# A change to a kernel

A Trainium2 kernel in raw Bass. Each change is traced through the code before it is run; then its result is given, and at the end why.

## The inputs

From the reference program:

~~~python
kernel_name = 'mk_pixart_resid_d1_seqx_r4_71a25c'
~~~

The reference program's inputs, by name, type and shape:

~~~text
x: float32 [4, 512, 512]
ctx_2048: float32 [4, 512, 512]
itok_B_779_1933: int32 [4]
L0_ffn_gate_w: float32 [8, 512]
L0_ffn_w1: float32 [8, 512, 352]
L0_ffn_w2: float32 [8, 352, 512]
L0_ffn_w3: float32 [8, 512, 352]
L0_ffn_sw1: float32 [512, 352]
L0_ffn_sw2: float32 [352, 512]
L0_ffn_sw3: float32 [512, 352]
~~~

## The kernel

This version passes the check below. Parts that the changes do not touch are left out, as marked.

~~~python
from contextlib import ExitStack
import numpy as np
import concourse.bass as bass
from concourse import mybir
ALU = mybir.AluOpType
ACT = mybir.ActivationFunctionType
AX = mybir.AxisListType
F32 = mybir.dt.float32
F32R = mybir.dt.float32r
BF16 = mybir.dt.bfloat16
I32 = mybir.dt.int32
U32 = mybir.dt.uint32
P = 128
EPS = 1e-5
HEADS = 8
DH = 64
SCALE = 1.0 / (DH ** 0.5 * float(np.log(20)))
def spread_blocks(sp, blocks, rows, landed):
    for a in range(4):
        sp.dma_start(blocks[a * 32:(a + 1) * 32], rows[:, bass.ts(a, P)]).then_inc(landed, 16)
def turn_blocks(nc, turned, blocks):
    return nc.vector.transpose(turned.rearrange("p c (i q) -> p q c i", q=4),
                               blocks.rearrange("p q (i c) -> p q c i", c=turned.shape[1]))
def part_sum(part):
    return 32 if part == 2 else 16
def load_part(sp, weights, part, w, landed):
    f = weights["f"][part]
    if part < 2:
        sp.dma_start(f[:, :, :], w.rearrange("(p c) h -> p c h", p=P)).then_inc(landed, 16)
        return
    m = f.shape[1] - 1
    H = w.shape[0]
    sp.dma_start(f[:, 0:m, :], w[0:m * P].rearrange("(m p) n -> p m n", p=P)).then_inc(landed, 16)
    sp.dma_start(f[0:H - m * P, m, :], w[m * P:H]).then_inc(landed, 16)
def split_high(nc, weights, part, p, made):
    f, hi = weights["f"][part], weights["hi"][p][part]
    if part < 2:
        nc.scalar.activation(hi[:, :, :], f[:, :, :], ACT.Copy).then_inc(made, 1)
        return
    m, r = f.shape[1] - 1, weights["last_rows"]
    nc.scalar.activation(hi[:, 0:m, :], f[:, 0:m, :], ACT.Copy).then_inc(made, 1)
    nc.scalar.activation(hi[0:r, m, :], f[0:r, m, :], ACT.Copy).then_inc(made, 1)
def split_low(nc, weights, part, p, made, eng):
    f, hi, lo = weights["f"][part], weights["hi"][p][part], weights["lo"][p][part]
    if part < 2:
        eng.tensor_tensor(lo[:, :, :], f[:, :, :], hi[:, :, :].bitcast(F32), ALU.subtract).then_inc(made, 1)
        return
    m, r = f.shape[1] - 1, weights["last_rows"]
    eng.tensor_tensor(lo[:, 0:m, :], f[:, 0:m, :], hi[:, 0:m, :].bitcast(F32), ALU.subtract).then_inc(made, 1)
    eng.tensor_tensor(lo[0:r, m, :], f[0:r, m, :], hi[0:r, m, :].bitcast(F32), ALU.subtract).then_inc(made, 1)
def weight_pieces(weights):
    rows = weights["last_rows"]
    last = weights["f"][2].shape[1] - 1
    return [(part, c, P) for part in range(2) for c in range(weights["f"][part].shape[1])] + \
           [(2, m, rows if m == last else P) for m in range(last + 1)]
def attention_block(nc, ctx, block, sem, dims, dram, keep):
    B, C, L = dims["B"], dims["C"], dims["L"]
    NH = B * HEADS
    NT = B * C // P
    KC = L // P
    def sb(name, shape, dt=F32):
        return ctx.enter_context(nc.sbuf_tensor(name, shape, dt))
# ... lines 63 to 65 left out
    E, H = dims["E"], dims["H"]
# ... lines 67 to 69 left out
    q_f = sb("q_f", [DH, L])
    q_hi = [sb(f"q_hi{p}", [P, L], F32R) for p in range(2)]
    q_lo = [sb(f"q_lo{p}", [P, L], F32R) for p in range(2)]
    k_hl = [sb(f"k_hl{p}", [P, L], F32R) for p in range(2)]
    k_h1 = [sb(f"k_h1{p}", [P, L], F32R) for p in range(2)]
    v_t = [sb(f"v_t{p}", [P, KC, 2, DH]) for p in range(2)]
    probs = [[xt[:, :, (NT - KC) * P:NT * P], keep["x_rows"][:, :, :]],
             [sb(f"probs{p}", [P, KC, L])[:, :, :] for p in range(2)]]
    numer = sb("numer", [P, L])
    sums_t = sb("sums_t", [P, L])
    half_sum = sb("half_sum", [P, P])
    recip_col = sb("recip_col", [P, L // 32])
    recip = sb("recip", [P, L])
    attn = sb("attn", [P, L])
    x_hat = [sb(f"x_hat{p}", [P, L]) for p in range(3)]
    x_blocks = [sb(f"x_blocks{p}", [P, 4, P]) for p in range(2)]
    x_turned = sb("x_turned", [P, KC, P])
    gate_sb = sb("gate_sb", [E, L])
    neg_ident = sb("neg_ident", [P, P], F32R)
    zeros_f = sb("zeros_f", [P, L])
    stats = [sb(f"stats{p}", [P, 6]) for p in range(2)]
    mv = [sb(f"mv{p}", [P, 2]) for p in range(2)]
    rstd = sb("rstd", [P, 4])
    var_e = sb("var_e", [P, 1])
    minus_half = sb("minus_half", [P, 1])
    stats2 = sb("stats2", [P, 6])
    mv2 = sb("mv2", [P, 2])
    rstd2 = sb("rstd2", [P, 2])
    qmax = [sb(f"qmax{p}", [P, KC], F32R) for p in range(2)]
    len_i = sb("len_i", [P, B], I32)
    len_f = sb("len_f", [P, B])
    len_ln = sb("len_ln", [P, B])
    s_pair = sb("s_pair", [P, NH // 2])
    ps_max = ctx.enter_context(nc.psum_tensor("ps_max", [P, 2, L], F32))
    ps_s = ctx.enter_context(nc.psum_tensor("ps_s", [P, KC, L], F32))
    ps_o = ctx.enter_context(nc.psum_tensor("ps_o", [P, L], F32))
    ps_d = ctx.enter_context(nc.psum_tensor("ps_d", [P, L], F32))
    len_landed = sem("len_landed")
    x1_landed = [sem(f"x1_landed{g}") for g in range(NT // 2)]
    x_landed = [sem(f"head_x_landed{p}") for p in range(2)]
    k_landed = [sem(f"k_landed{p}") for p in range(2)]
    rows_landed = [sem(f"k_rows_landed{p}") for p in range(2)]
    pad_stored = sem("pad_stored")
    ident_zero = sem("ident_zero")
    ident_made = sem("ident_made")
    consts_made = sem("consts_made")
    len_cast = sem("len_cast")
    len_logged = sem("len_logged")
    scale_made = sem("scale_made")
    stats_raw = sem("stats_raw")
    stats_made = sem("stats_made")
    rstd_step = sem("rstd_step")
    rstd_both = sem("rstd_both")
    rstd_made = sem("rstd_made")
# ... lines 124 to 143 left out
    stats2_raw = sem("stats2_raw")
    stats2_made = sem("stats2_made")
    rstd2_made = sem("rstd2_made")
    xhat_made = sem("xhat_made")
    xhat_stored = sem("xhat_stored")
    blocks_landed = sem("xhat_blocks_landed")
# ... lines 150 to 158 left out
    last_stored = sem("last_stored")
    pool_passed, act_passed, dve_passed, sp_passed = (sem(f"{e}_passed") for e in ("pool", "act", "dve", "sp"))
    x_rows = dram["x"].rearrange("b (h d) l -> (b h) d l", d=DH)
    c_rows = dram["ctx"].rearrange("b (h d) l -> (b h) d l", d=DH)
# ... lines 163 to 165 left out
    pieces = weight_pieces(weights)
    def within(i, p, ahead=0):
        return not isinstance(i, int) or 0 <= 2 * i + p + ahead < NH
    @block.sync
    def _(sp):
        def load(i, b):
            for p in range(2):
# ... lines 173 to 182 left out
                for half in head_rows:
                    sp.dma_start(kd[p][half, :], c_rows[2 * i + p]).then_inc(k_landed[p], 16)
            if not isinstance(i, int) or i >= 2:
                pairs = i - 1 if isinstance(i, int) else sp.snap(i - 1)
                sp.wait_ge(v_made, pairs)
                sp.sem_inc(sp_passed, 1)
            for a in range(4):
                sp.dma_start(k_rows[b][a * 32:(a + 1) * 32, :, :], k_pairs[i, a]).then_inc(rows_landed[b], 16)
        def store(t, b, rows):
            made, turned = t + 1, t - 1
            if not isinstance(t, int):
                made, turned = sp.snap(made), sp.snap(turned)
            sp.wait_ge(xhat_made, made)
            if not isinstance(t, int):
                sp.sem_inc(sp_passed, 1)
            if not isinstance(t, int) or t >= 2:
                sp.wait_ge(blocks_turned, turned)
            if not isinstance(t, int):
                sp.sem_inc(sp_passed, 1)
            spread_blocks(sp, x_blocks[b], x_hat[rows], blocks_landed)
            sp.dma_start(xn_rows[bass.ts(t, P), :], x_hat[rows][:, :]).then_inc(xhat_stored, 16)
        def load_x1(g):
            rows = dram["x"].rearrange("b (t p) l -> p (b t) l", p=P)
            tiles = slice(2 * g, 2 * g + 2)
            sp.dma_start(x1[:, tiles, :], rows[:, tiles]).then_inc(x1_landed[g], 16)
        def load_weight(n):
            load_part(sp, weights, n, (dram["sw1"], dram["sw3"], dram["sw2"])[n], w_landed[n])
# ... lines 210 to 234 left out
        load_x1(6)
        load_x1(7)
        with sp.Fori(2, (NT - 4) // 2) as k:
            for b in range(2):
                load(k * 2 + (4 + b), b)
                store(k * 2 + (b - 1), 1 - b, 1 - b)
        for t in range(NT - 5, NT - 3):
            store(t, t % 2, t % 2)
        for t, b in ((NT - 3, 2), (NT - 2, 1), (NT - 1, 0)):
            sp.wait_ge(xhat_made, t + 1)
            sp.dma_start(xn_rows[bass.ts(t, P), :], x_hat[b][:, :]).then_inc(last_stored, 16)
        sp.wait_ge(pad_stored, 32)
    @block.gpsimd
    def _(pool):
        nc.gpsimd.memset(ident[:, :], 0.0).then_inc(ident_zero, 1)
        pool.wait_ge(ident_zero, 1)
        nc.gpsimd.affine_select(out=ident[:, :], in_=ident[:, :], compare_op=ALU.not_equal, fill=1.0, base=0,
                                pattern=[[-1, P]], channel_multiplier=1).then_inc(ident_made, 1)
        nc.gpsimd.memset(minus_half[:, :], -0.5).then_inc(ident_zero, 1)
        pool.wait_ge(ident_zero, 2)
        def inverse_sigma(made, count, mean_var, out):
            nc.gpsimd.tensor_scalar(var_e[:, :], mean_var[:, 1:2], EPS, None, ALU.add).then_inc(rstd_step, 1)
            pool.wait_ge(rstd_step, count * 2 + 1)
            nc.gpsimd.tensor_tensor(out[:, 0:1], var_e[:, :], minus_half[:, :], ALU.pow).then_inc(rstd_step, 1)
            pool.wait_ge(rstd_step, count * 2 + 2)
            pool.sem_inc(pool_passed, 1)
            nc.gpsimd.tensor_scalar(out[:, 1:2], mean_var[:, 0:1], out[:, 0:1], -1.0, ALU.mult,
                                    ALU.mult).then_inc(made, 1)
        def pair_sigma(i, calls):
            pool.wait_ge(stats_made, i + 3)
            pool.sem_inc(pool_passed, 1)
            nc.gpsimd.tensor_scalar(var_e[:, :], mv[0][:, 1:2], EPS, None, ALU.add).then_inc(rstd_step, 1)
            pool.wait_ge(rstd_step, calls * 2 + 1)
            pool.sem_inc(pool_passed, 1)
            nc.gpsimd.tensor_tensor(rstd[:, 0:4:2], var_e[:, :].to_broadcast([P, 2]),
                                    minus_half[:, :].to_broadcast([P, 2]), ALU.pow).then_inc(rstd_step, 1)
            pool.wait_ge(rstd_step, calls * 2 + 2)
            pool.sem_inc(pool_passed, 1)
            nc.gpsimd.tensor_scalar(rstd[:, 1:4:2], mv[0][:, 0:1].to_broadcast([P, 2]), rstd[:, 0:1], -1.0, ALU.mult,
                                    ALU.mult).then_inc(rstd_both, 1)
            pool.wait_ge(rstd_both, i - 1)
            pool.sem_inc(pool_passed, 1)
            nc.gpsimd.tensor_copy(rstd[DH:P, 0:2], rstd[0:DH, 0:2]).then_inc(rstd_made, 1)
            nc.gpsimd.tensor_copy(rstd[0:DH, 2:4], rstd[DH:P, 2:4]).then_inc(rstd_made, 1)
        def queries(i, p, calls):
            if isinstance(i, int) and i < 2:
                pool.wait_ge(stats_made, 2 * i + p + 1)
                pool.sem_inc(pool_passed, 1)
                inverse_sigma(rstd_made, calls, mv[p], rstd[:, 2 * p:2 * p + 2])
                pool.wait_ge(rstd_made, 2 * i + p + 1)
            else:
                pool.wait_ge(rstd_made, 2 * i + 2)
            pool.wait_ge(khi_made, 2 * i + p + 1)
            nc.gpsimd.tensor_tensor(k_hl[p][DH:P, :], kd[p][DH:P, :], k_hl[p][DH:P, :].bitcast(F32),
                                    ALU.subtract).then_inc(klo_made, 1)
            pool.wait_ge(klo_made, 2 * i + p + 1)
            pool.sem_inc(pool_passed, 1)
            nc.gpsimd.tensor_scalar(q_f[:, :], xd[p][0:DH, :], rstd[0:DH, 2 * p:2 * p + 1],
                                    rstd[0:DH, 2 * p + 1:2 * p + 2], ALU.mult, ALU.add).then_inc(qf_made, 1)
            pool.wait_ge(qhi_made, 2 * i + p + 1)
            pool.wait_ge(qf_made, 2 * i + p + 1)
            nc.gpsimd.tensor_tensor(q_lo[p][0:DH, :], q_f[:, :], q_hi[p][0:DH, :].bitcast(F32),
                                    ALU.subtract).then_inc(qlo_made, 1)
            pool.wait_ge(klo_made, 2 * i + p + 1)
            pool.wait_ge(qlo_made, 2 * i + p + 1)
            pool.sem_inc(pool_passed, 1)
        def add_attention(i):
            pool.wait_ge(attn_made, i + 1)
            nc.gpsimd.tensor_tensor(x1[:, i, :], x1[:, i, :], attn[:, :], ALU.add).then_inc(x1_made, 1)
            pool.wait_ge(x1_made, i + 1)
            pool.sem_inc(pool_passed, 1)
        def tile_sigma(t, calls):
            if not isinstance(t, int) or t >= 1:
                pool.wait_ge(xhat_made, t)
            pool.wait_ge(stats2_made, t + 1)
            pool.sem_inc(pool_passed, 1)
            inverse_sigma(rstd2_made, calls, mv2, rstd2)
        for n in range(3):
            queries(n // 2, n % 2, n)
        def pair(i, calls):
            if within(i, 0, 3):
                queries(i + 1, 1, calls)
                if isinstance(i, int) and i == 0:
                    calls += 1
            if within(i, 0, 4):
                pair_sigma(i + 2, calls)
                calls += 1
                queries(i + 2, 0, calls)
            if isinstance(i, int) and i == 1:
                pool.wait_ge(x1_landed[0], 16)
            if not isinstance(i, int) or 1 <= i < NT - 1:
                add_attention(i - 1)
            if not isinstance(i, int) or i >= 2:
                tile_sigma(i - 2, calls)
                pool.wait_ge(rstd2_made, i - 1)
                pool.sem_inc(pool_passed, 1)
        pair(0, 3)
        pair(1, 5)
        with pool.Fori(2, NT - 2) as i:
            pair(i, i * 2 + 2)
        calls = (NT - 2) * 2 + 2
        pair(NT - 2, calls)
        pair(NT - 1, calls + 1)
        for t in range(2):
            tile_sigma(NT - 2 + t, calls + 2 + t)
    @block.scalar
    def _(act):
        def highs(i, p):
            keys_high(i, p)
            queries_high(i, p)
        def keys_high(i, p):
            act.wait_ge(k_landed[p], 32 * (i + 1))
            if not isinstance(i, int) or i >= 1:
                act.wait_ge(s_ready, 2 * (2 * i + p - 1))
            nc.scalar.activation(k_hl[p][:, :], kd[p][:, :], ACT.Copy).then_inc(khi_made, 1)
        def queries_high(i, p):
            if isinstance(i, int) and i < 2:
                act.wait_ge(rstd_made, 2 * i + p + 1)
            else:
                act.wait_ge(rstd_made, 2 * i + 2)
            act.wait_ge(x_landed[p], 32 * (i + 1))
            nc.scalar.activation(q_hi[p][:, :], xd[p][:, :], ACT.Identity, scale=rstd[:, 2 * p:2 * p + 1],
                                 bias=rstd[:, 2 * p + 1:2 * p + 2]).then_inc(qhi_made, 1)
            nc.scalar.activation(k_h1[p][0:DH, :], kd[p][0:DH, :], ACT.Copy).then_inc(kh1_made, 1)
        def max_row(i, p):
            act.wait_ge(row_ready, 2 * i + p + 1)
            nc.scalar.activation(q_lo[p][DH:DH + 1, :], ps_max[0:1, 1, :], ACT.Copy).then_inc(row_made, 1)
        def exponents(i, p, b):
            if not isinstance(i, int) or i >= 2:
                act.wait_ge(pv_done, i - 1)
            for half in range(2):
                c = slice(half * KC // 2, (half + 1) * KC // 2)
                act.wait_ge(s_ready, 2 * (2 * i + p) + half + 1)
                act.sem_inc(act_passed, 1)
                nc.scalar.activation(probs[b][p][:, c, :], ps_s[:, c, :], ACT.Exp,
                                     scale=s_pair[:, bass.ts(i, 1)]).then_inc(exp_done, 1)
        def numerators(i):
            act.wait_ge(pv_done, i + 1)
            if not isinstance(i, int) or i >= 1:
                act.wait_ge(attn_made, i)
            nc.scalar.activation(numer[:, :], ps_o[:, :], ACT.Copy).then_inc(numer_made, 1)
        def tile_norm(t, b):
            act.wait_ge(rstd2_made, t + 1)
            if not isinstance(t, int) or t >= 1 and b < 2:
                before = min(t, NT - 3) if isinstance(t, int) else t
                act.wait_ge(xhat_stored, 16 * before)
                act.wait_ge(blocks_landed, 64 * before)
            nc.scalar.activation(x_hat[b][:, :], x1[:, bass.ts(t, 1), :].rearrange("p o l -> p (o l)"), ACT.Identity,
                                 scale=rstd2[:, 0:1], bias=rstd2[:, 1:2]).then_inc(xhat_made, 1)
        def tile_copy(t):
            act.wait_ge(blocks_turned, t + 1)
            nc.scalar.activation(xt[:, :, bass.ts(t, P)], x_turned[:, :, :], ACT.Copy).then_inc(xt_made, 1)
        def step(i, p, b):
            if p and within(i, p, -3):
                numerators(i - 1)
            prepared = (i + 1, 1) if p == 0 else (i + 2, 0)
            if within(i, p, 3):
                keys_high(*prepared)
            if within(i, p, 1):
                exponents(*((i, 1, b) if p == 0 else (i + 1, 0, 1 - b)))
            if within(i, p, 3):
                queries_high(*prepared)
            if within(i, p, 2):
                max_row(i + 1, p)
            if p == 0 and within(i, p, -6):
                tile_norm(i - 3, 1 - b)
            if p and within(i, p, -9):
                tile_copy(i - 4)
        def piece_high(n):
            part, c, r = pieces[n]
            act.wait_ge(w_landed[part], part_sum(part))
            nc.scalar.activation(weights["hi"][0][part][0:r, c, :], weights["f"][part][0:r, c, :],
                                 ACT.Copy).then_inc(whi_made, 1)
# ... lines 408 to 434 left out
    def _(dve):
# ... lines 436 to 449 left out
        for b in range(2):
            nc.vector.tensor_tensor(half_sum[:, :].rearrange("p (a b c) -> p a b c", a=2, b=2)[:, :, b, :],
                                    halves[:, :, 0, :], halves[:, :, 1, :], ALU.add)
        nc.vector.tensor_scalar(neg_ident[:, :], ident[:, :], -1.0, None, ALU.mult).then_inc(consts_made, 1)
        def head_stats(i, p):
            dve.wait_ge(x_landed[p], 32 * (i + 1))
            nc.vector.bn_stats(stats[p][:, :], xd[p][:, :]).then_inc(stats_raw, 1)
            if not isinstance(i, int) or i >= 1:
                dve.wait_ge(rstd_made, 2 * i + p - 1)
            dve.wait_ge(stats_raw, 2 * i + p + 1)
            dve.sem_inc(dve_passed, 1)
            nc.vector.bn_aggr(mv[p][:, :], stats[p][:, :]).then_inc(stats_made, 1)
        def pair_stats(i):
            if isinstance(i, int):
                dve.wait_ge(x1_landed[i // 2], 16)
            dve.wait_ge(rstd_made, 2 * i)
            nc.vector.bn_stats(stats[0][:, :], x1[:, i, :]).then_inc(stats_raw, 1)
            dve.wait_ge(stats_raw, i + 3)
            dve.sem_inc(dve_passed, 1)
            nc.vector.bn_aggr(mv[0][:, :], stats[0][:, :]).then_inc(stats_made, 1)
        def values(i, b, turns):
            dve.wait_ge(rows_landed[b], 64 * (turns + 1))
            if not isinstance(i, int) or i >= 2:
                dve.wait_ge(pv_done, i - 1)
            for p in range(2):
                last = nc.vector.transpose(v_t[b][:, :, p, :].rearrange("p c (g j) -> p g c j", g=2),
                                           k_rows[b][:, 2 * p:2 * p + 2, :].rearrange("p g (j c) -> p g c j", c=KC))
            last.then_inc(v_made, 1)
        def take_max(i, p, c):
            dve.wait_ge(max_ready, 4 * (2 * i + p) + c + 1)
            nc.vector.tensor_reduce(qmax[p][:, c:c + 1], ps_max[:, c % 2, :], AX.X, ALU.max).then_inc(max_taken, 1)
        def turn_sums(i):
            dve.wait_ge(pv_done, i + 1)
            if not isinstance(i, int) or i >= 1:
                dve.wait_ge(sums_added, i)
            nc.vector.transpose(sums_t[:, :], ps_d[:, :]).then_inc(sums_turned, 1)
        def invert(i):
            dve.wait_ge(sums_added, i + 1)
            if not isinstance(i, int) or i >= 1:
                dve.wait_ge(recip_made, 2 * i)
            nc.vector.reciprocal(recip_col[:, :], ps_d[:, 0:L // 32]).then_inc(recip_made, 1)
        def normalize(i):
            dve.wait_ge(recip_made, 2 * i + 1)
            nc.vector.transpose(recip[:, :],
                                recip_col[:, :].unsqueeze(2).to_broadcast([P, L // 32, 32])).then_inc(recip_made, 1)
            dve.wait_ge(recip_made, 2 * i + 2)
            dve.wait_ge(numer_made, i + 1)
            if isinstance(i, int) and i == NT - 1:
                dve.wait_ge(x1_last, 1)
            elif not isinstance(i, int) or i >= 1:
                dve.wait_ge(x1_made, i)
            nc.vector.tensor_tensor(attn[:, :], numer[:, :], recip[:, :], ALU.mult).then_inc(attn_made, 1)
        def add_last(t):
            dve.wait_ge(attn_made, t + 1)
            nc.vector.tensor_tensor(x1[:, t, :], x1[:, t, :], attn[:, :], ALU.add).then_inc(x1_last, 1)
        def tile_stats(t):
            if isinstance(t, int) and t >= NT - 2:
                dve.wait_ge(x1_last, t - NT + 3)
            else:
                dve.wait_ge(x1_made, t + 1)
            if not isinstance(t, int) or t >= 1:
                dve.wait_ge(rstd2_made, t)
            nc.vector.bn_stats(stats2[:, :], x1[:, t, :]).then_inc(stats2_raw, 1)
            dve.wait_ge(stats2_raw, t + 1)
            dve.sem_inc(dve_passed, 1)
            nc.vector.bn_aggr(mv2[:, :], stats2[:, :]).then_inc(stats2_made, 1)
        def tile_turn(t, b):
            dve.wait_ge(blocks_landed, 64 * (t + 1))
            if not isinstance(t, int) or t >= 1:
                dve.wait_ge(xt_made, t)
            turn_blocks(nc, x_turned[:, :, :], x_blocks[b]).then_inc(blocks_turned, 1)
# ... lines 521 to 527 left out
        nc.vector.tensor_scalar(s_pair[:, :].rearrange("p (b h) -> p b h", b=B),
                                len_ln[:, :].unsqueeze(2).to_broadcast([P, B, HEADS // 2]), SCALE, None,
                                ALU.mult).then_inc(scale_made, 1)
        values(0, 0, 0)
        head_stats(1, 0)
        for c in range(KC):
            take_max(0, 1, c)
        def step(i, p, b, turns):
            if within(i, p, 2):
                take_max(i + 1, p, 0)
            if p and within(i, p, -3):
                turn_sums(i - 1)
            if isinstance(i, int) and i == 0:
                if p:
                    pair_stats(2)
                else:
                    head_stats(1, 1)
            elif p == 0 and within(i, p, 4):
                pair_stats(i + 2)
            if within(i, p, 2):
                for c in range(1, KC):
                    take_max(i + 1, p, c)
            if p and within(i, p, -3):
                invert(i - 1)
                normalize(i - 1)
            if p == 0 and within(i, p, -2):
                values(i, b, turns)
            if p == 0 and within(i, p, -4):
                tile_stats(i - 2)
            if p == 0 and within(i, p, -8):
                tile_turn(i - 4, b)
        def piece_low(n):
            part, c, r = pieces[n]
            hi = weights["hi"][0][part][0:r, c, :]
            dve.wait_ge(whi_made, n + 1)
            nc.vector.tensor_tensor(weights["lo"][0][part][0:r, c, :], weights["f"][part][0:r, c, :], hi.bitcast(F32),
                                    ALU.subtract).then_inc(wlo_made, 1)
        for i in range(10):
            for p in range(2):
                step(i, p, i % 2, i // 2)
                if 0 <= 2 * i + p - 7 < len(pieces):
                    piece_low(2 * i + p - 7)
        for g in range(6, NT // 2):
            dve.wait_ge(x1_landed[g], 16)
        with dve.Fori(0, (NT - 12) // 2) as k:
            for b in range(2):
                step(k * 2 + (10 + b), 0, b, k + 5)
                step(k * 2 + (10 + b), 1, b, k + 5)
        step(NT - 2, 0, 0, NT // 2 - 1)
        step(NT - 2, 1, 0, NT // 2 - 1)
        step(NT - 1, 0, 1, NT // 2 - 1)
        keep["dve"] = {"turn_sums": turn_sums, "invert": invert, "normalize": normalize, "add_last": add_last,
                       "tile_stats": tile_stats, "tile_turn": tile_turn}
    @block.tensor
    def _(pe):
        def max_scores(i, p, c):
            if c == 0:
                pe.wait_ge(klo_made, 2 * i + p + 1)
                pe.wait_ge(qhi_made, 2 * i + p + 1)
            if c >= 2 or p or not isinstance(i, int) or i >= 1:
                pe.wait_ge(max_taken, 4 * (2 * i + p) + c - 1)
            if c == 1 and (p or not isinstance(i, int) or i >= 1):
                pe.wait_ge(row_made, 2 * i + p)
            nc.tensor.matmul(ps_max[:, c % 2, :], q_hi[p][:, bass.ts(c, P)], k_hl[p][:, :], start=True,
                             stop=True).then_inc(max_ready, 1)
        def spread_row(i, p):
            pe.wait_ge(max_taken, 4 * (2 * i + p) + 4)
            for c in range(KC):
                last = nc.tensor.matmul(ps_max[0:1, 1, bass.ts(c, P)], qmax[p][:, c:c + 1], neg_ident[:, :], start=True,
                                        stop=True)
            last.then_inc(row_ready, 1)
        def chunk_keys(k, c, rows):
            return k[0:rows, c:L:KC]
        def scores_high(i, p):
            if p or not isinstance(i, int) or i >= 1:
                pe.wait_ge(exp_done, 2 * (2 * i + p))
            for c in range(KC):
                nc.tensor.matmul(ps_s[:, c, :], chunk_keys(k_hl[p], c, P), q_hi[p][:, :], start=True, stop=False)
        def scores_low(i, p):
            pe.wait_ge(row_made, 2 * i + p + 1)
            pe.wait_ge(kh1_made, 2 * i + p + 1)
            pe.wait_ge(qlo_made, 2 * i + p + 1)
            for c in range(KC):
                last = nc.tensor.matmul(ps_s[:, c, :], chunk_keys(k_h1[p], c, 96), q_lo[p][0:96, :],
                                        start=False, stop=True)
                if c % 2:
                    last.then_inc(s_ready, 1)
        def weigh_values(i, b, c):
            if c == 0:
                pe.wait_ge(v_made, i + 1)
                if not isinstance(i, int) or i >= 1:
                    pe.wait_ge(numer_made, i)
            if c % 2 == 0:
                pe.wait_ge(exp_done, 4 * i + 3 + c // 2)
            for p in range(2):
                nc.tensor.matmul(ps_o[head_rows[p], :], v_t[b][:, c, p, :], probs[b][p][:, c, :], start=c == 0,
                                 stop=c == KC - 1)
        def add_halves(i):
            pe.wait_ge(sums_turned, i + 1)
            nc.tensor.matmul(ps_d[:, 0:L // 32], half_sum[:, :], sums_t[:, 0:L:32], start=True,
                             stop=True).then_inc(sums_added, 1)
# ... lines 629 to 701 left out
def experts_block(nc, ctx, block, sem, dims, dram, keep):
    T, L, E, H = dims["T"], dims["L"], dims["E"], dims["H"]
    NT = T // P
    GROUP = 2 * P
    NS = T // GROUP
    NX = 2 * T // GROUP + E - 1
    NA = dims["shared_first"]
    LAST = NS + NX - 1
    KC = L // P
    MH = -(-H // P)
    HR = [min(P, H - m * P) for m in range(MH)]
    CH = 8
    NC = 2 * NT // CH
    assert NS == 8 and NX % 2 == 1 and KC == 4 and MH == 3 and E == 8 and 4 <= NA < NS and NC == 4
    def sb(name, shape, dt=F32):
        return ctx.enter_context(nc.sbuf_tensor(name, shape, dt))
    def ps(name, shape, dt=F32):
        return ctx.enter_context(nc.psum_tensor(name, shape, dt))
# ... lines 720 to 730 left out
    x_turned = [xt[:, 2 + b, 0:KC * GROUP].rearrange("p (c t) -> p c t", c=KC) for b in range(2)]
    def pair_of(tile):
        return tile.rearrange("p c h -> p (c h)")[:, 0:2 * L].rearrange("p (j l) -> p j l", j=2)
    slots_in = [sb(f"slots_in{p}", [P, 2], U32) for p in range(2)]
# ... lines 735 to 748 left out
    before = sb("before", [P, E])
# ... lines 750 to 784 left out
    NZ = len(both)
# ... lines 786 to 802 left out
    S = {n: sem(n) for n in names}
# ... lines 804 to 811 left out
    def at_least(v, bound):
        return not isinstance(v, int) or v >= bound
    def at_most(v, bound):
        return not isinstance(v, int) or v <= bound
    def routed(s):
        return not isinstance(s, int) or 0 <= s < NX
    def shared_group(s):
        return NA + s if s < 0 else NA + s - NX
    @block.sync
    def _(sp):
        def load(k, w, parts):
            for part in parts:
                if isinstance(k, int) and k == 1:
                    sp.wait_ge(first["high"], len(weight_pieces(weights)))
                    sp.wait_ge(first["low"], len(weight_pieces(weights)))
                if at_least(k, 2):
                    if part < 2:
                        sp.wait_ge(S["upper_lo_made"], 2 * k - 3 + part)
                    else:
                        sp.wait_ge(S["lower_lo_made"], 2 * k - 2)
                load_part(sp, weights, part, w[part], w_landed[part])
        def load_group(s, parts):
            e = sp.value_load(group_e[0:1, bass.ds(s, 1)], min_val=0, max_val=E - 1)
            load(s + 1, [dram["w1"][e], dram["w3"][e], dram["w2"][e]], parts)
# ... lines 836 to 850 left out
        def load_both(t):
            sp.dma_start(both[t % NZ], ys_pairs[:, t]).then_inc(both_landed[t % NZ], 16)
        def store(t):
            sp.dma_start(out[bass.ts(t, P), :], x1[:, t, :]).then_inc(S["out_stored"], 16)
# ... lines 855 to 887 left out
    def _(pool):
        pool.wait_ge(first["weighed"], NT)
        nc.gpsimd.memset(upper[:, :], 1.0).then_inc(S["upper_zero"], 1)
        pool.wait_ge(S["upper_zero"], 1)
        nc.gpsimd.affine_select(out=upper[:, :], in_=upper[:, :], compare_op=ALU.is_gt, fill=0.0, base=0,
                                pattern=[[1, P]], channel_multiplier=-1).then_inc(S["upper_made"], 1)
        def count_up(out, pattern, base, step):
            nc.gpsimd.iota(out, pattern, base=base, channel_multiplier=step,
                           allow_small_or_imprecise_dtypes=True).then_inc(S["iota_made"], 1)
# ... lines 897 to 903 left out
        def slots_out_for(s, p, h):
            if at_least(s, 2):
                pool.wait_ge(y_stored[p], 32 * h)
            if not isinstance(s, int):
                pool.sem_inc(S["gather_passed"], 1)
            nc.gpsimd.tensor_copy(slots_out[p][:, :], dst_table[:, bass.ts(s, 2)]).then_inc(S["outs_made"], 1)
        def fetch(s, h, p):
            if isinstance(s, int) and s == 2:
# ... lines 912 to 914 left out
            if not isinstance(s, int):
                pool.sem_inc(S["gather_passed"], 1)
            nc.gpsimd.tensor_copy(slots_in[p][:, :], src_table[:, bass.ts(s, 2)]).then_inc(S["ins_made"], 1)
            pool.wait_ge(S["ins_made"], s + 1)
            pool.sem_inc(S["gather_passed"], 1)
# ... lines 920 to 923 left out
        def scatter(s, p):
            for j in range(2):
                pool.wait_ge(S["outs_made"], s + 1)
                pool.wait_ge(S["y_taken"], 2 * (NA + s) + j + 1)
                pool.sem_inc(S["gather_passed"], 1)
                nc.gpsimd.indirect_dma_start(
                    ys, bass.IndirectOffsetOnAxis(ap=slots_out[p][:, j:j + 1], axis=0), y_sb[p][j][:, :],
                    None).then_inc(y_stored[p], 16)
        def step(s, p, h):
            if at_most(s, NX - 2):
                slots_out_for(s + 1, 1 - p, h + p)
            scatter(s, p)
            if at_most(s, NX - 5):
                fetch(s + 4, h + 2, p)
# ... lines 938 to 954 left out
    def steps(eng, step):
        for s in range(-NA, 2):
            step(s, s % 2, s // 2)
        with eng.Fori(1, (NX - 3) // 2) as k:
            for p in range(2):
                step(k * 2 + p, p, k)
        for s in range(NX - 3, NX + NS - NA):
            step(s, s % 2, s // 2)
    PART = (slice(0, NT - L // P), slice(NT - L // P, NT))
    def early(G):
        return isinstance(G, int) and G < NA
    def late(G):
        return isinstance(G, int) and G >= NA + NX
    def x_set(p):
        return (NA + p) % 2
    @block.scalar
    def _(act):
        def split_x(s, p):
            G = NA + s
# ... lines 974 to 986 left out
        def round_hidden(G, m):
            r = HR[m]
            act.wait_ge(S["gf_made"], 3 * G + m + 1)
            if at_least(G, 1):
                act.wait_ge(S["y_ready"], 2 * G)
            nc.scalar.activation(g_hi[0:r, m, :], g_f[0:r, m, :], ACT.Copy).then_inc(S["ghi_made"], 1)
        def logits(q):
            act.wait_ge(S["logits_ready"], q + 1)
            nc.scalar.activation(logits_t[:, bass.ts(q, L)], ps_l[:, q % 2, :], ACT.Copy).then_inc(S["logits_made"], 1)
        def exponents(n):
            tiles = PART[n]
            act.wait_ge(S["logits_turned"], n + 1)
            nc.scalar.activation(e_neg[:, tiles, :],
                                 ps_r[:, 0, :].rearrange("p (i e) -> p i e", e=E)[:, tiles, :], ACT.Exp,
                                 scale=-1.0).then_inc(S["exp_made"], 1)
        def take_tile(n):
            act.wait_ge(S["tile_turned"], n + 1)
            nc.scalar.activation(xt[:, :, bass.ts(NT - 3 + n, P)], turned_at[n].rearrange("p (c t) -> p c t", c=KC),
                                 ACT.Copy).then_inc(S["xt_last"], 1)
        def gate(G, m):
            act.wait_ge(S["hu_ready"], 3 * G + m + 1)
            if at_least(G, 1):
                act.wait_ge(S["gf_made"], 3 * G + m - 2)
            nc.scalar.activation(silu[0:HR[m], m, :], ps_h[m][0:HR[m], 0, :], ACT.Silu).then_inc(S["silu_made"], 1)
        def weight_y(s, p, h):
            G = NA + s
            for j in range(2):
                if isinstance(s, int) and s == 0:
                    act.wait_ge(S["y_taken"], 2 * NA)
                act.wait_ge(S["y_ready"], 2 * G + j + 1)
                if at_least(s, 2):
                    act.wait_ge(y_stored[p], 32 * h)
                nc.scalar.activation(y_sb[p][j][:, :], ps_y[j][:, :], ACT.Copy).then_inc(S["y_taken"], 1)
        def upper_high(k, p, part):
            act.wait_ge(S["hu_ready"], 3 * (k + (NA - 2)))
            act.wait_ge(w_landed[part], 16 * k)
            split_high(nc, weights, part, p, S["upper_hi_made"])
        def lower_high(k, p):
            act.wait_ge(S["y_ready"], 2 * (k + (NA - 2)))
            act.wait_ge(w_landed[2], 32 * k)
            split_high(nc, weights, 2, p, S["lower_hi_made"])
# ... lines 1028 to 1051 left out
        def step(s, p, h):
            G = NA + s
# ... lines 1054 to 1075 left out
    def _(dve):
        def split_x(s, p):
            G = NA + s
# ... lines 1079 to 1089 left out
        def turn(s, h, p):
            dve.wait_ge(blocks_landed[p], 128 * (h + p))
            for j in range(2):
                turn_blocks(nc, x_turned[p][:, :, bass.ts(j, P)], x_blocks[p][:, j]).then_inc(S["turned"], 1)
        def hidden_product(G, m):
            r = HR[m]
            dve.wait_ge(S["silu_made"], 3 * G + m + 1)
            nc.vector.tensor_tensor(g_f[0:r, m, :], silu[0:r, m, :], ps_h[m][0:r, 1, :],
                                    ALU.mult).then_inc(S["gf_made"], 1)
        def hidden_low(G, m):
            r = HR[m]
            dve.wait_ge(S["ghi_made"], 3 * G + m + 1)
            if at_least(G, 1):
                dve.wait_ge(S["y_ready"], 2 * G)
            nc.vector.tensor_tensor(g_lo[0:r, m, :], g_f[0:r, m, :], g_hi[0:r, m, :].bitcast(F32),
                                    ALU.subtract).then_inc(S["glo_made"], 1)
        def hidden(G, m):
            r = HR[m]
            hidden_product(G, m)
            dve.wait_ge(S["gf_made"], 3 * G + m + 1)
            if at_least(G, 1):
                dve.wait_ge(S["y_ready"], 2 * G)
            nc.vector.tensor_copy(g_hi[0:r, m, :], g_f[0:r, m, :]).then_inc(S["ghi_made"], 1)
            hidden_low(G, m)
        def add_x1(s):
            for j in range(2):
                add_half(s, j)
        def add_half(s, j):
            G = NA + s
            dve.wait_ge(S["y_taken"], 2 * G)
            dve.wait_ge(S["y_ready"], 2 * G + j + 1)
            t = shared_group(s) * 2 + j
            nc.vector.tensor_tensor(x1[:, t, :], ps_y[j][:, :], x1[:, t, :], ALU.add).then_inc(S["y_taken"], 1)
        def upper_low(k, p, part):
            dve.wait_ge(S["upper_hi_made"], 2 * k - 1 + part)
            split_low(nc, weights, part, p, S["upper_lo_made"], nc.vector)
        def lower_low(k, p):
            dve.wait_ge(S["lower_hi_made"], 2 * k)
            split_low(nc, weights, 2, p, S["lower_lo_made"], nc.vector)
# ... lines 1129 to 1144 left out
        def choose():
            dve.wait_ge(S["score_step"], 8)
            dve.wait_ge(S["iota_made"], 7)
            for j in range(2):
                nc.vector.tensor_tensor(chosen[j][:, :, :], iota_e[:, :].unsqueeze(1).to_broadcast([P, NT, E]),
                                        top_f[:, :, j:j + 1].to_broadcast([P, NT, E]),
                                        ALU.is_equal).then_inc(S["score_step"], 1)
            dve.wait_ge(S["score_step"], 10)
            nc.vector.tensor_tensor(either[:, :, :], chosen[0][:, :, :], chosen[1][:, :, :],
                                    ALU.add).then_inc(S["either_made"], 1)
        def slot_weights():
            nc.vector.tensor_tensor(top_sum[:, :], top[:, :, 0], top[:, :, 1], ALU.add).then_inc(S["score_step"], 1)
            dve.wait_ge(S["score_step"], 11)
            nc.vector.tensor_scalar(top_sum[:, :], top_sum[:, :], 1e-20, None, ALU.add).then_inc(S["score_step"], 1)
            dve.wait_ge(S["score_step"], 12)
            nc.vector.reciprocal(top_inv[:, :], top_sum[:, :]).then_inc(S["score_step"], 1)
            dve.wait_ge(S["score_step"], 13)
            for j in range(2):
                nc.vector.scalar_tensor_tensor(weight_f[:, j, :], top[:, :, j], dims["routed_scale"],
                                               top_inv[:, :], ALU.mult, ALU.mult).then_inc(S["weights_made"], 1)
        route_steps = [0]
        def in_turn(ins):
            route_steps[0] += 1
            ins.then_inc(S["route_step"], 1)
            dve.wait_ge(S["route_step"], route_steps[0])
# ... lines 1170 to 1201 left out
        def expert_order():
            in_turn(nc.vector.tensor_tensor(past[:, :, :], ends[0:1, :].unsqueeze(1).to_broadcast([1, NX + 1, E]),
                                            iota_g[:, :].unsqueeze(2).to_broadcast([1, NX + 1, E]), ALU.is_le))
            in_turn(nc.vector.tensor_reduce(group_f[:, :], past[:, :, :], AX.X, ALU.add))
            nc.vector.tensor_scalar(group_e[:, :], group_f[:, :], float(E - 1), None, ALU.min).then_inc(S["group_made"], 1)
        def place_entries(n):
            if n == 0:
# ... lines 1209 to 1221 left out
            nc.vector.tensor_tensor(entry_at[n], place_at[n], rows[:, k].unsqueeze(2).to_broadcast([P, CH, 2 * NX]),
                                    ALU.mult).then_inc(S["spot_made"], 1)
        def read_table():
            done = [0]
            def in_turn(ins):
                done[0] += 1
                ins.then_inc(S["table_step"], 1)
                dve.wait_ge(S["table_step"], done[0])
# ... lines 1230 to 1240 left out
        def add_plane(t, j):
            if j == 0:
                dve.wait_ge(both_landed[t % NZ], 16 * (t // NZ + 1))
                if 2 * NA <= t < NT - 2:
                    dve.wait_ge(S["y_taken"], 2 * NX + t + 1)
            else:
                dve.wait_ge(S["plane_added"], t + 1)
            nc.vector.scalar_tensor_tensor(x1[:, t, :], both[t % NZ][:, j, :], weight_f[:, j, t:t + 1], x1[:, t, :],
                                           ALU.mult, ALU.add).then_inc(S["combined" if j else "plane_added"], 1)
        def combine(tiles):
            for t in tiles:
                add_plane(t, 0)
                add_plane(t, 1)
        def last_groups(s, p, tiles):
            G = NA + s
# ... lines 1256 to 1269 left out
        def at(s, G, ahead):
            return isinstance(s, int) and s == G - NA + ahead
# ... lines 1272 to 1296 left out
        def step(s, p, h):
            G = NA + s
# ... lines 1299 to 1336 left out
        head["tile_stats"](NT - 2)
# ... lines 1338 to 1342 left out
        head["tile_stats"](NT - 1)
# ... lines 1344 to 1354 left out
    def _(pe):
        def up(s, p, tiles):
            G = NA + s
# ... lines 1358 to 1376 left out
        def down(s, p, halves=(0, 1)):
            G = NA + s
# ... lines 1379 to 1396 left out
        def logits(q):
            pe.wait_ge(first["xt"], min((q + 1) * (L // P), NT - 3))
            if q == 3:
                pe.wait_ge(S["xt_last"], 3)
            if q >= 2:
                pe.wait_ge(S["logits_made"], q - 1)
            for c in range(KC):
                last = nc.tensor.matmul(ps_l[c * 32:(c + 1) * 32, q % 2, :], gate_t[:, c, :], xt[:, c, bass.ts(q, L)],
                                        start=True, stop=True)
            last.then_inc(S["logits_ready"], 1)
        def turn_logits(n):
            pe.wait_ge(S["logits_made"], 3 + n)
            if n:
                pe.wait_ge(S["exp_made"], n)
            for i in range(PART[n].start, PART[n].stop):
                last = nc.tensor.matmul(ps_r[:, 0, i * E:(i + 1) * E], logits_t[:, bass.ts(i, P)], gate_sum[:, :],
                                        start=True, stop=True)
            last.then_inc(S["logits_turned"], 1)
        def turn_tile(n, b):
            pe.wait_ge(first["x_hat"], NT - 2 + n)
            for c in range(KC):
                last = nc.tensor.transpose(turned_at[n][:, bass.ts(c, P)], x_hat[b][:, c:L:KC], ident[:, :])
            last.then_inc(S["tile_turned"], 1)
        def turn_rows():
            pe.wait_ge(x_landed[0], 32)
            for j in range(2):
                for c in range(KC):
                    last = nc.tensor.transpose(ps_l[:, j, bass.ts(c, P)], x_rows[:, j, c:L:KC], ident[:, :])
                last.then_inc(S["rows_turned"], 1)
        def count_ranks():
            pe.wait_ge(S["either_made"], 1)
            pe.wait_ge(S["upper_made"], 1)
            pe.wait_ge(S["consts_set"], 1)
            by_expert = either[:, :, :].rearrange("p i e -> p e i")
            nc.tensor.matmul(ps_r[:, 1, :], upper[:, :], by_expert, start=True, stop=True)
            nc.tensor.matmul(ps_r[:, 2, :], ones_b[:, :], by_expert, start=True, stop=True).then_inc(S["ranks_ready"], 1)
        def fill_table(parts):
            for n in parts:
                pe.wait_ge(S["row_made"], n + 1)
                pe.wait_ge(S["spot_made"], n + 1)
                for k in range(CH):
                    last = nc.tensor.matmul(slot_sums, row_at[n][:, k, :], entry_at[n][:, k, :],
                                            start=n == 0 and k == 0, stop=n == NC - 1 and k == CH - 1)
                last.then_inc(S["entries_placed"], 1)
        def at(s, G):
            return isinstance(s, int) and s == G - NA
# ... lines 1443 to 1458 left out
        def step(s, p, h):
            G = NA + s
# ... lines 1461 to 1476 left out
def build(nc, ins, out):
    x = ins["x"]
    B, C, L = x.shape
    E, _, H = ins["L0_ffn_w1"].shape
    T = B * C
    NT = T // P
    NX = 2 * T // (2 * P) + E - 1
    dims = {"B": B, "C": C, "L": L, "T": T, "E": E, "H": H, "routed_scale": 2.5,
            "shared_first": 4}
    dram = {
# ... lines 1487 to 1489 left out
        "xn": nc.dram_tensor("xn", (T + P, L), F32, kind="Internal").ap(),
        "ys": nc.dram_tensor("ys", (2 * T + NX * 2 * P, L), F32, kind="Internal").ap(),
    }
    with ExitStack() as common:
        def sb(name, shape, dt=F32):
            return common.enter_context(nc.sbuf_tensor(name, shape, dt))
# ... lines 1496 to 1500 left out
        KC, MH = L // P, -(-H // P)
# ... lines 1502 to 1505 left out
        def sem_of(stage):
            return lambda name: common.enter_context(nc.semaphore(f"{stage}_{name}"))
# ... lines 1508 to 1511 left out
_INS = ['x', 'ctx_2048', 'itok_B_779_1933', 'L0_ffn_gate_w', 'L0_ffn_w1', 'L0_ffn_w2', 'L0_ffn_w3', 'L0_ffn_sw1',
        'L0_ffn_sw2', 'L0_ffn_sw3']
def kernel(**inputs):
# ... lines 1515 to 1518 left out
    for name in _INS:
        a = np.ascontiguousarray(inputs[name])
        arrays[f"in_{name}_dram"] = a
        aps[name] = nc.dram_tensor(f"in_{name}_dram", a.shape, mybir.dt.from_np(a.dtype), kind="ExternalInput").ap()
    shape = inputs["x"].shape
    rows = shape[0] * shape[1]
    out = nc.dram_tensor("out_0_dram", (rows + P, shape[2]), F32, kind="ExternalOutput").ap()
# ... lines 1526 to 1529 left out
~~~

## The check

Each version is built for the chip and then run in the instruction-level simulator with its race detector on. The run must end, and the outputs must be finite and agree with the reference within bounds. A version can fail by a data race, a semaphore race, a deadlock, NaN or inf, wrong values, a read of memory that it has not written, or a refusal by the build. The simulator fills memory that was never written with NaN and refuses most reads of bytes that still belong to an earlier tile. The race detector takes semaphore waits and drains, with what follows from them, as order. Queue order serves between TensorE's matmuls and transposes, except in the row-tile case below; on another engine it does not order a compute instruction's write after an earlier compute instruction's read, whatever the distance. It also counts as data races, when nothing orders them, two engines on one PSUM bank and 32-partition quadrant, reads included; two matmuls from different row tiles of one tiling mode into one bank and quadrant; and two Pool instructions in which different Q7 cores both read or both write the same 16 partitions, the cores being counted from each operand's start partition. A wait on an engine's compute instruction covers its earlier compute instructions. Most reads of SBUF or PSUM bytes last written under another tensor's name are refused, padding included.

## Change 1, to the kernel above

~~~diff
--- before.py
+++ after.py
@@ -88,13 +88,16 @@
     neg_ident = sb("neg_ident", [P, P], F32R)
     zeros_f = sb("zeros_f", [P, L])
     stats = [sb(f"stats{p}", [P, 6]) for p in range(2)]
-    mv = [sb(f"mv{p}", [P, 2]) for p in range(2)]
-    rstd = sb("rstd", [P, 4])
-    var_e = sb("var_e", [P, 1])
+    mv_both = sb("mv_both", [P, 2, 2])
+    mv = [mv_both[:, 0, :], sb("mv1", [P, 2])[:, :]]
+    rstd_all = sb("rstd_all", [P, 2, 2, 2])
+    rstd = rstd_all[:, 0, :, :].rearrange("p h s -> p (h s)")
+    var_both = sb("var_both", [P, 2])
+    var_e = var_both[:, 0:1]
     minus_half = sb("minus_half", [P, 1])
     stats2 = sb("stats2", [P, 6])
-    mv2 = sb("mv2", [P, 2])
-    rstd2 = sb("rstd2", [P, 2])
+    mv2 = mv_both[:, 1, :]
+    rstd2 = rstd_all[:, 1, 0, :]
     qmax = [sb(f"qmax{p}", [P, KC], F32R) for p in range(2)]
     len_i = sb("len_i", [P, B], I32)
     len_f = sb("len_f", [P, B])
@@ -253,26 +256,36 @@
         nc.gpsimd.memset(minus_half[:, :], -0.5).then_inc(ident_zero, 1)
         pool.wait_ge(ident_zero, 2)
         def inverse_sigma(made, count, mean_var, out):
-            nc.gpsimd.tensor_scalar(var_e[:, :], mean_var[:, 1:2], EPS, None, ALU.add).then_inc(rstd_step, 1)
+            nc.gpsimd.tensor_scalar(var_e, mean_var[:, 1:2], EPS, None, ALU.add).then_inc(rstd_step, 1)
             pool.wait_ge(rstd_step, count * 2 + 1)
-            nc.gpsimd.tensor_tensor(out[:, 0:1], var_e[:, :], minus_half[:, :], ALU.pow).then_inc(rstd_step, 1)
+            nc.gpsimd.tensor_tensor(out[:, 0:1], var_e, minus_half[:, :], ALU.pow).then_inc(rstd_step, 1)
             pool.wait_ge(rstd_step, count * 2 + 2)
             pool.sem_inc(pool_passed, 1)
             nc.gpsimd.tensor_scalar(out[:, 1:2], mean_var[:, 0:1], out[:, 0:1], -1.0, ALU.mult,
                                     ALU.mult).then_inc(made, 1)
-        def pair_sigma(i, calls):
+        def pair_sigma(i, calls, tile):
             pool.wait_ge(stats_made, i + 3)
+            if tile:
+                if not isinstance(i, int) or i >= 6:
+                    pool.wait_ge(xhat_made, i - 5)
+                pool.wait_ge(stats2_made, i - 4)
             pool.sem_inc(pool_passed, 1)
-            nc.gpsimd.tensor_scalar(var_e[:, :], mv[0][:, 1:2], EPS, None, ALU.add).then_inc(rstd_step, 1)
+            n = 2 if tile else 1
+            nc.gpsimd.tensor_scalar(var_both[:, 0:n], mv_both[:, 0:n, 1], EPS, None, ALU.add).then_inc(rstd_step, 1)
             pool.wait_ge(rstd_step, calls * 2 + 1)
             pool.sem_inc(pool_passed, 1)
-            nc.gpsimd.tensor_tensor(rstd[:, 0:4:2], var_e[:, :].to_broadcast([P, 2]),
-                                    minus_half[:, :].to_broadcast([P, 2]), ALU.pow).then_inc(rstd_step, 1)
+            nc.gpsimd.tensor_tensor(rstd_all[:, 0:n, :, 0], var_both[:, 0:n].unsqueeze(2).to_broadcast([P, n, 2]),
+                                    minus_half[:, :].unsqueeze(2).to_broadcast([P, n, 2]), ALU.pow).then_inc(rstd_step, 1)
             pool.wait_ge(rstd_step, calls * 2 + 2)
             pool.sem_inc(pool_passed, 1)
             nc.gpsimd.tensor_scalar(rstd[:, 1:4:2], mv[0][:, 0:1].to_broadcast([P, 2]), rstd[:, 0:1], -1.0, ALU.mult,
                                     ALU.mult).then_inc(rstd_both, 1)
+            if tile:
+                nc.gpsimd.tensor_scalar(rstd2[:, 1:2], mv2[:, 0:1], rstd2[:, 0:1], -1.0, ALU.mult,
+                                        ALU.mult).then_inc(rstd2_made, 1)
             pool.wait_ge(rstd_both, i - 1)
+            if tile:
+                pool.wait_ge(rstd2_made, i - 4)
             pool.sem_inc(pool_passed, 1)
             nc.gpsimd.tensor_copy(rstd[DH:P, 0:2], rstd[0:DH, 0:2]).then_inc(rstd_made, 1)
             nc.gpsimd.tensor_copy(rstd[0:DH, 2:4], rstd[DH:P, 2:4]).then_inc(rstd_made, 1)
@@ -309,6 +322,8 @@
             pool.wait_ge(stats2_made, t + 1)
             pool.sem_inc(pool_passed, 1)
             inverse_sigma(rstd2_made, calls, mv2, rstd2)
+            pool.wait_ge(rstd2_made, t + 1)
+            pool.sem_inc(pool_passed, 1)
         for n in range(3):
             queries(n // 2, n % 2, n)
         def pair(i, calls):
@@ -317,26 +332,25 @@
                 if isinstance(i, int) and i == 0:
                     calls += 1
             if within(i, 0, 4):
-                pair_sigma(i + 2, calls)
+                pair_sigma(i + 2, calls, not isinstance(i, int) or i >= 3)
                 calls += 1
                 queries(i + 2, 0, calls)
             if isinstance(i, int) and i == 1:
                 pool.wait_ge(x1_landed[0], 16)
             if not isinstance(i, int) or 1 <= i < NT - 1:
                 add_attention(i - 1)
-            if not isinstance(i, int) or i >= 2:
-                tile_sigma(i - 2, calls)
-                pool.wait_ge(rstd2_made, i - 1)
-                pool.sem_inc(pool_passed, 1)
         pair(0, 3)
         pair(1, 5)
-        with pool.Fori(2, NT - 2) as i:
-            pair(i, i * 2 + 2)
-        calls = (NT - 2) * 2 + 2
+        pair(2, 6)
+        with pool.Fori(3, NT - 2) as i:
+            pair(i, i + 4)
+        calls = NT + 2
         pair(NT - 2, calls)
-        pair(NT - 1, calls + 1)
-        for t in range(2):
-            tile_sigma(NT - 2 + t, calls + 2 + t)
+        tile_sigma(NT - 5, calls)
+        tile_sigma(NT - 4, calls + 1)
+        pair(NT - 1, calls + 2)
+        for t in range(NT - 3, NT):
+            tile_sigma(t, calls + 5 + t - NT)
     @block.scalar
     def _(act):
         def highs(i, p):
@@ -552,7 +566,10 @@
                 normalize(i - 1)
             if p == 0 and within(i, p, -2):
                 values(i, b, turns)
-            if p == 0 and within(i, p, -4):
+            if isinstance(i, int) and i >= NT - 2:
+                if p == 0:
+                    tile_stats(i - 2)
+            elif p and within(i, p, -4):
                 tile_stats(i - 2)
             if p == 0 and within(i, p, -8):
                 tile_turn(i - 4, b)
~~~

### Trace

1. The hunks in order.
- Allocation: `mv[0]` and `mv2` become halves of `mv_both` [P,2,2]. `rstd` and `rstd2` become views of `rstd_all` [P,2,2,2]. `var_e` is column 0 of `var_both`.
- `inverse_sigma`: only the spelling of `var_e` changes.
- `pair_sigma` gains `tile`: it then handles tile i-5 in the same add and pow, adds one `rstd2_made`, and waits on `xhat_made`, `stats2_made` and `rstd2_made`.
- `tile_sigma` takes over the trailing `rstd2_made` wait.
- `pair` loses its `tile_sigma(i - 2, calls)` call. The Pool loop starts at 3, `calls` is recounted, and tiles NT-5 to NT-1 run by hand at the end.
- DVE `step`: `tile_stats(i - 2)` moves from p == 0 to p == 1, except for i >= NT - 2, where it stays at p == 0.

2. Constants. `assert NS == 8` with GROUP = 256 gives T = 2048, so NT = 16. NT = B·C/128 with C = 512 gives B = 4 and NH = 32. `within(i, 0, 4)` holds for i <= 13, and `within(i, 0, 3)` for i <= 14.

3. Are the new operands legal and written before they are read? With n = 2, `var_both[:, 0:2]` is written from `mv_both[:, 0:2, 1]`. The first tile call has i = 5 and waits `stats2_made` >= 1, so `mv2` has been written. The pow writes `rstd_all[:, 0:2, :, 0]`, shape [P,2,2], matching both broadcasts. Column `rstd_all[:, 1, 1, 0]` is scrap. Everything is fp32 SBUF on Pool, with partitions in dim 0. With n = 1 the row of tile data is not touched. The SBUF growth is a few dozen bytes.

4. Does the `rstd_step` count agree? Queries 0, 1, 2 use calls 0 to 2. `pair(0, 3)` uses 3 in `queries(1, 1, 3)` and 4 in `pair_sigma(2)`. `pair(1, 5)` uses 5, and `pair(2, 6)` uses 6. The loop gives i + 4: i = 3 is 7, i = 13 is 17. Then `calls` = NT + 2 = 18. Tiles 11 and 12 use 18 and 19, and tiles 13 to 15 use 18 + 5 + t - 16 = 20, 21, 22. Every value is consecutive.

5. Is each tile's sigma made once? The loop calls `pair_sigma(i + 2, ..., True)`, tile i - 3: i = 3 gives tile 0, i = 13 gives tile 10. Tiles 11 to 15 follow by hand. That gives `rstd2_made` = 11 when the loop ends, and 16 in all.

6. Is `rstd2` overwritten while ScalarE still reads it? For tile t the pow follows `pool.wait_ge(xhat_made, i - 5)`, which is t, so `tile_norm(t - 1)` has completed. `mv2` is rewritten by `bn_aggr` for tile t only after `dve.wait_ge(rstd2_made, t)`, and the last reader of tile t-1's `mv2` is the instruction that increments it. `var_both` is rewritten only after the pow that read it was waited on through `rstd_step`. These accesses are ordered.

7. The partition-crossing copies at the end of `pair_sigma` follow `rstd2_made` >= i - 4 as well as `rstd_both`. The Trainium skill's GPSIMD page says that consecutive Pool instructions do not synchronise the Q7 cores and that a semaphore wait must. Both preceding instructions are waited on here.

8. Does the steady state advance? Take a middle trip, i = 8. Pool's `pair_sigma(10)` waits `stats_made` >= 13, from DVE `pair_stats(10)` at step (8, 0). It also waits `stats2_made` >= 6, from `tile_stats(5)` at DVE step (7, 1). That one waits `x1_made` >= 6, from `add_attention(5)` in Pool `pair(6)`, and `rstd2_made` >= 5, tile 4, made in Pool `pair(7)`. It also waits `xhat_made` >= 5, from `tile_norm(4)` at ScalarE step (7, 0), which needs tile 4 from `pair(7)`. All lie earlier, so this trip advances.

9. In the same trip Pool `pair(8)` ends with `add_attention(7)`, waiting `attn_made` >= 8, from `normalize(7)` at DVE step (8, 1). In that step `tile_stats(6)` comes after `normalize(7)`. DVE step (8, 0) now holds no wait on `rstd2_made`, so Pool and DVE do not cross.

10. DVE tail. The loop `dve.Fori(0, (NT - 12) // 2)` covers i = 10 to 13, with symbolic i, so it takes the `elif p` branch. Step (13, 1) runs `normalize(12)`, bringing `attn_made` to 13, then `tile_stats(11)`, which waits `rstd2_made` >= 11. Tile 10 from Pool `pair(13)` supplies that. Next is `step(NT - 2, 0, ...)`: i = 14, an int, p = 0, so `tile_stats(12)` is issued here.

11. What does `tile_stats(12)` wait for? t = 12 is below NT - 2, so `dve.wait_ge(x1_made, 13)`, which `add_attention(12)` in `pair(13)` supplies. Then `dve.wait_ge(rstd2_made, 12)`. By step 5 the count stands at 11 after the Pool loop; the twelfth increment is tile 11.

12. Where does Pool make tile 11? In `tile_sigma(NT - 5, calls)`, placed after `pair(NT - 2, calls)`. In `pair(14, 18)` the call `within(14, 0, 4)` is 32 < 32, false, so no `pair_sigma` runs. `queries(15, 1, 18)` runs, and then `1 <= 14 < 15` holds, so `add_attention(13)` runs and begins with `pool.wait_ge(attn_made, 14)`.

13. Where is the fourteenth `attn_made`? Only `normalize` increments it in the printed DVE code, once per pair; the first is `normalize(0)` at step (1, 1), because `within(1, 1, -3)` is 0. `normalize(13)` sits in step (14, 1), behind step (14, 0) in the same DVE stream. DVE waits in step (14, 0) for `rstd2_made` = 12, and Pool waits in `pair(14)` for `attn_made` = 14. Each lies behind the other's wait.

14. Could another increment break the ring? `rstd2_made` is incremented only by `pair_sigma` with `tile` and by `tile_sigma`, both on Pool in program order. The Pool block is printed whole. Before the change `pair(13)` made tile 11 with `tile_sigma(i - 2)`, so DVE's step (14, 0) was satisfied; that supply moved behind `add_attention(13)` while the tail's `tile_stats` stayed at p == 0. The ring is real and depends on no timing.

15. The remaining places: tiles 12 to 15 would follow with consistent counts, but they are not reached. ScalarE also stops at `tile_norm(11)`, waiting `rstd2_made` >= 12.

16. Forecast: the earlier accesses examined are ordered, and the tail holds a wait cycle between Pool and DVE that arises on every schedule. A hang is expected before any output completes.

Verdict before the run: it deadlocks (chance of passing: 3 in 100).

### Result

The version deadlocked.

~~~text
DeadlockException: Deadlock detected!
simulate(): machine quiescent with 15 timeline(s) still parked — deadlock:
  Core 0: PL waits for DVE, DVE waits for PL.
  The program has branches, so an instruction said to be still to come may never run.
  Core 0: PL is stuck at I-725 (TensorTensor, kernel.py:316): attention_attn_made (Sem145) is 13 and must be >= 14. DVE I-2245 (TensorTensor, kernel.py:515) would add 1, but comes 15 instructions after I-2219, where DVE is stuck; 2 more instructions would add to it.
  Core 0: DVE is stuck at I-2219 (BNStats, kernel.py:526): attention_rstd2_made (Sem149) is 11 and must be >= 12. PL I-736 (TensorScalarPtr, kernel.py:264) would add 1, but comes 6 instructions after I-725, where PL is stuck; 4 more instructions would add to it.
  Core 0: ACT is stuck at I-1452 (EventSemaphore, just before kernel.py:396): attention_rstd2_made (Sem149) is 11 and must be >= 12. PL I-736 (TensorScalarPtr, kernel.py:264) would add 1, but comes 6 instructions after I-725
~~~

## Trying a fix

Steps 10 to 14 found this ring. Pool's line carries `attn_made` 13 of 14, in `add_attention(13)`; DVE's carries `rstd2_made` 11 of 12, in `tile_stats(12)`. The cut ACT line is `tile_norm(11)`, also missing the twelfth.

~~~diff
--- before.py
+++ after.py
@@ -346,6 +346,6 @@
             pair(i, i + 4)
         calls = NT + 2
+        tile_sigma(NT - 5, calls)
         pair(NT - 2, calls)
-        tile_sigma(NT - 5, calls)
         tile_sigma(NT - 4, calls + 1)
         pair(NT - 1, calls + 2)
~~~

Tile 11 needs `stats2_made` 12 from DVE step (13, 1) and `xhat_made` 11 from ScalarE step (13, 0); both precede the waits that hung. `pair(14)` makes no `rstd_step` increment, so calls 18 to 22 stay consecutive, and `tile_sigma` ends by waiting on its own result before `queries(15, 1)`. Tile 12 still follows `add_attention(13)`, as `tile_stats(13)` requires. The remaining risk is a race or a left-out tail line that the hang hid. Chance of passing: 90 in 100.

The patched version passed the check.

The run confirms that making tile 11 before `pair(NT - 2, calls)` cures the hang with no data race or semaphore race reported; the patched version was not run on a chip. The merged `pair_sigma` stays. `queries(15, 1)` now stands behind tile 11's waits. One reason given before the run is wrong: `tile_stats(13)` waits for `x1_made` 14 and `rstd2_made` 13, and does not require that tile 12 follow `add_attention(13)`. Moving `tile_stats(12)` to p == 1 alone would not serve: `tile_norm(11)` precedes `numerators(13)`, which `normalize(13)` needs. That alternative was not run, and the ScalarE lines that call `step` are left out, so the order of its steps is taken from the printed body of `step` and the message.

## Why change 1 failed

Before the change `pair(13)` ended with `tile_sigma(i - 2, calls)`, tile 11, ahead of `add_attention(13)`.

The rule comes from the code and the message: engines hang when each stands at an unmet wait and every increment that could meet it lies behind another of these waits. The Trainium skill's page on hangs names unsatisfiable waits as a cause, so a chip would hang too (not run).

The trace in hindsight. The forecast was right; steps 10 to 13 decide it. Step 15's ScalarE stop at 12 is confirmed as well. One number is false, in step 3: "The SBUF growth is a few dozen bytes." The listed tensors held 13 fp32 per partition and now hold 16, so the growth is 12 bytes before any padding; nothing hangs on it. The patched version settles the doubts about operands, `rstd_step` counts and the shared buffers in the simulator only.

To carry over. When a producer call moves later in one engine's stream, check for each consumer left at its old place which waits now stand before the increment, and run the first and last trips by hand as well.
